# A change to a kernel

A Trainium2 kernel in raw Bass. Each change is traced through the code before it is run; then its result is given, and at the end why.

## The inputs

The reference program's inputs, by name, type and shape:

~~~text
x: float32 [3125, 256]
src: int32 [50000]
dst: int32 [50000]
edge_attr_64: float32 [50000, 64]
edge_weight: float32 [50000]
edge_weight_n2: float32 [50000]
L0_gnn_gamma: float32 [256]
L0_gnn_beta: float32 [256]
L0_gnn_W_in: float32 [256, 256]
L0_gnn_b_in: float32 [256]
L0_gnn_W_out: float32 [256, 256]
L0_gnn_b_out: float32 [256]
L0_gnn_W_x2i: float32 [512, 512]
L0_gnn_b_x2i: float32 [512]
L0_gnn_W_h2h: float32 [256, 512]
L1_gnn_Wl: float32 [3, 256, 256]
L1_gnn_bl: float32 [3, 256]
L1_gnn_Wr: float32 [3, 256, 256]
L1_gnn_We: float32 [3, 256, 64]
L1_gnn_be: float32 [3, 256]
L2_gnn_W_pre: float32 [256, 256]
L2_gnn_b_pre: float32 [256]
L2_gnn_W1: float32 [256, 256]
L2_gnn_b1: float32 [256]
L2_gnn_W2: float32 [256, 256]
L2_gnn_b2: float32 [256]
L2_gnn_W_post: float32 [256, 256]
L2_gnn_b_post: float32 [256]
L3_gnn_W: float32 [256, 256]
L3_gnn_b: float32 [256]
L3_gnn_gamma: float32 [256]
L3_gnn_beta: float32 [256]
~~~

## The kernel

This version passes the check below. Parts that the changes do not touch are left out, as marked.

~~~python
import math
from contextlib import ExitStack
import concourse.bass as bass
from concourse import mybir
F32 = mybir.dt.float32
F16 = mybir.dt.float16
BF16 = mybir.dt.bfloat16
I32 = mybir.dt.int32
U32 = mybir.dt.uint32
ALU = mybir.AluOpType
ACT = mybir.ActivationFunctionType
AX = mybir.AxisListType
P = 125
EPS = 1e-5
WIDE = 4
EC = 8
QUAD = 4
PIECES = 5
SUMS = 5
SC = 10
EXACT = 2048
def places(events):
    return {e: n + 1 for n, e in enumerate(events)}
def build_gnn(nc, x, src, dst, edge_attr, edge_w, edge_w2, gamma0, beta0, W_in, b_in, W_out, b_out, W_x2i, b_x2i,
              W_h2h, Wl, bl, Wr, We, be, W_pre, b_pre, W1, b1, W2, b2, W_post, b_post, W3, b3, gamma3, beta3, out):
    N, D = x.shape
    NT = N // P
    E, EA = edge_attr.shape
    ET = E // P
    CH = ET // EC
    AW = EA + 1
    COLS = WIDE * P
    LAYERS = Wl.shape[0]
    HALVES = D // 128
    RANGES = [(r * WIDE, min(WIDE, NT - r * WIDE)) for r in range(-(-NT // WIDE))]
    NR = len(RANGES)
    ROWS = NT // PIECES
    ZERO, REPEAT = 1000, 6
    SLAB = 128 * ZERO * REPEAT
    CELLS = -(-(N * N + QUAD * P) // SLAB) * SLAB
    in_mat = nc.dram_tensor("in_mat", [CELLS, 2], F32, kind="Internal").ap()
    out_mat = nc.dram_tensor("out_mat", [CELLS, 1], F32, kind="Internal").ap()
    count_mat = nc.dram_tensor("count_mat", [N, N], F16, kind="Internal").ap()
    sum_tab = [nc.dram_tensor(f"sum_tab{q}", [N + P, AW], F32, kind="Internal").ap() for q in range(SUMS)]
    attr_val = nc.dram_tensor("attr_val", [P, ET * AW], F32, kind="Internal").ap()
    sums_T = nc.dram_tensor("sums_T", [AW, N], F32, kind="Internal").ap()
    deg_rows = nc.dram_tensor("deg_rows", [2, N], F32, kind="Internal").ap()
    STEPS = [(0, r, m) for r in range(NR) for m in ("in", "out")] + [(p, r, "count") for p in range(1, 7) for r in range(NR)]
    LAST_OF = {}
    for m, (p, r, _) in enumerate(STEPS):
        LAST_OF[p, r] = m
    EPI = [(p, r) for p in range(7) for r in range(NR)]
    OUTS = {0: ["O"], 1: ["O"], 2: ["O"], 3: ["O", "O2"], 4: ["O"], 5: ["O", "O2"], 6: []}
    TRS = {0: ["T"], 1: ["T"], 2: ["T"], 3: ["T", "T2"], 4: [], 5: ["T2"], 6: []}
    AT = 3
    TR_AT = places(["w%d" % i for i in range(2 * LAYERS + LAYERS)] + [("feat", t) for t in range(NT)]
# ... lines 57 to 59 left out
    OUT_AT = places(["mean", "var"] + [("feat", t) for t in range(NT)]
                    + [(p, r, s, k) for p, r in EPI for s in OUTS[p] for k in range(RANGES[r][1])])
    NORM = [(p, r) for p, r in EPI if p in (0, 3, 5)]
    GATE_AT = places([(p, r, k) for p, r in NORM for k in range(RANGES[r][1])])
    NORM_AT = places(NORM + [("F", t) for t in range(NT)])
    NAT_AT = places([("feat", t) for t in range(NT)]
                    + [(p, r, k) for p, r in EPI if 1 <= p <= 5 for k in range(RANGES[r][1])])
    AGR_AT = places([(p, r) for p, r in EPI if p >= 4])
    LOAD = {}
# ... lines 69 to 77 left out
    ROW_AT = {}
# ... lines 79 to 83 left out
    with ExitStack() as ctx:
        def sb(name, shape, dt=F32):
            return ctx.enter_context(nc.sbuf_tensor(name, shape, dt))
        def sem(name):
            return ctx.enter_context(nc.semaphore(name))
        psum = ctx.enter_context(nc.psum_tensor("psum", [128, 8, 512], F32))
        X = sb("X", [128, NT * D])
        B = [sb(f"B{i}", [128, NT * D]) for i in range(3)]
        ring = sb("ring", [128, 5 * ROWS * COLS])
        agg = sb("agg", [128, 2, 2, COLS])
        xT = sb("xT", [128, 2, COLS])
        rowbuf = sb("rowbuf", [128, 4 * COLS])
        wl0 = sb("wl0", [128, 8 * 512])
        wl1 = sb("wl1", [128, LAYERS * 4 * D])
        wE = sb("wE", [AW, LAYERS * D])
        brow = sb("brow", [6, 2 * D])
        ident = sb("ident", [128, 128])
        ident16 = sb("ident16", [128, 128], F16)
        gate = sb("gate", [128, 2, 512])
        cols = sb("cols", [128, 6, 2])
        small = sb("small", [128, 320])
        nat = lambda t_: t_[0:P, :].rearrange("p (t f) -> p t f", t=NT)
        Xn, Bn = nat(X), [nat(b) for b in B]
        K = 7
# ... lines 108 to 115 left out
        w_pre, w_1, w_2, w_post = (w3(wl0, i * 512, 2, D) for i in range(4))
        w_3 = w3(wl0, 2048, 2, D)
        w_preT = w3(wl0, 2560, 2, D)
        w_fold = w_pre
        w_lT = [w3(wl1, (2 * l) * 512, 2, D) for l in range(LAYERS)]
        w_rT = [w3(wl1, (2 * l + 1) * 512, 2, D) for l in range(LAYERS)]
        bias_row = {"io": 0, "x2i": 1, 0: 2, 1: 3, 2: 4, "post": 5, "fold": 0}
        c_pre, c_1, c_2, c_3, c_gamma, c_beta = (cols[:, i, :] for i in range(6))
        so = [0]
        def tiny(n, parts=P):
            so[0] += n
            return small[0:parts, so[0] - n:so[0]]
        mv = tiny(2 * WIDE).rearrange("p (k c) -> p k c", c=2)
        bn6 = tiny(6 * WIDE).rearrange("p (k c) -> p k c", c=6)
        std, rstd = tiny(WIDE), tiny(WIDE)
# ... lines 131 to 136 left out
        top = tiny(2 * NR)
        low_, most, top1 = tiny(1), tiny(1), tiny(1)
        scale, unscale, power, unused = tiny(1, 128), tiny(1, 128), tiny(1, 128), tiny(1, 128)
        peak, power2 = tiny(2), tiny(2, 128)
        scale0 = tiny(2, 128)
        ROOM = 2.0 ** -max(0, math.ceil(math.log2(2 * E / 65504)))
        flag = tiny(1).bitcast(I32)
        at_sum_now = [tiny(SC).bitcast(U32) for _ in range(2)]
        mv3 = gate[:, 0, 0:4].rearrange("p (h c) -> p h c", c=2)
        std3, scale3, shift3 = gate[:, 0, 4:6], gate[:, 0, 6:8], gate[:, 0, 8:10]
        acc = lambda m: psum[:, 2 * (m % 2):2 * (m % 2) + 2, 0:COLS]
        trp = psum[:, 4:6, 0:512]
        outp = lambda n: psum[0:P, 6 + n % 2, :]
        ro = [0]
        def carve(n):
            ro[0] += n
            return ring[0:P, ro[0] - n:ro[0]]
# ... lines 154 to 195 left out
        def row_slots(m, j):
            r = STEPS[m][1]
            one = 2 * COLS if r < NR - 1 else 2 * RANGES[r][1] * P
            base = LOAD[False, m, j][0] * 2 * ROWS * COLS
            return ring[0:P, base:base + ROWS * one].rearrange("p (t x) -> p t x", t=ROWS)
        def slot(m, j, wide=False):
            p, r, what = STEPS[m]
            s, w = LOAD[wide, m, j][0], RANGES[r][1] * P
            if p and wide:
                a = ring[0:P, s * 2 * ROWS * COLS:s * 2 * ROWS * COLS + 2 * ROWS * w]
                return a.rearrange("p (t n c) -> p t n c", t=ROWS, c=2)
            if p == 0:
                a = row_slots(m, j)
                return a.rearrange("p t (n c) -> p t n c", c=2)[:, :, 0:w] if what == "in" else a[:, :, 0:w]
            base = s * ROWS * COLS
            return ring[0:P, base:base + ROWS * COLS].bitcast(F16)[:, 0:ROWS * w].rearrange("p (t n) -> p t n", t=ROWS)
        def split_slot(m, j):
            p, r, what = STEPS[m]
            w, a = RANGES[r][1] * P, row_slots(m, j)
            if what == "in":
                return a.bitcast(F16).rearrange("p t (n c) -> p t n c", c=4)[:, :, 0:w, 0:2]
            half = a.shape[2] // 2
            return a[:, :, half:half + w].bitcast(F16).rearrange("p t (c n) -> p t n c", c=2)
        names = ("zeros zero_in zero_out edges_in x_in w_in raw_in row_in mask_step masks prep edges_ready bcast cell_T eq_ready "
                 "sums_done vals_ready at_ready eq_step in_done out_sc_done sc_at w2_in link_s tr_done tr_read "
                 "out_done out_read agg_ready piece_used gates gate_used nat_ready agr_ready mv_ready std_ready norm_ready ident16_ready "
                 "ones_ready stat count_copied tab_in deg_step deg_rows_out outT_ready fin_ready y_stored "
                 "zero_sum ocol count_max flag_ready split_hi split_lo scale_ready wE_ready max_ready w_step feat_hi feat_split hi_ready lo_ready scale0_ready peak_ready row_used").split()
        S = {n: sem(n) for n in names}
        row_in = [sem(f"row_in{k}") for k in range(2 * ROWS)]
        count_stored = [sem(f"count_stored{h}") for h in range(2)]
        attr_stored = [sem(f"attr_stored{h}") for h in range(2)]
        attr_in = [sem(f"attr_in{h}") for h in range(2)]
        sc_in = [sem(f"sc_in{h}") for h in range(2)]
# ... lines 230 to 274 left out
        def ahead(work, m, j):
            n = m * PIECES + j
            for k in ([0, 1] if n == 0 else [n + 1]):
                if n < 2 * NR * PIECES and k < 2 * NR * PIECES:
                    work(*divmod(k, PIECES))
        SRC = {1: Xn, 2: Bn[0], 3: Bn[1], 4: Bn[0], 5: Bn[1], 6: Bn[0]}
        block = ctx.enter_context(nc.Block())
        Z_IN, Z_OUT = 2 * CELLS // SLAB, CELLS // SLAB
        @block.sync
        def _(sp):
            for a, b in ((src_i, src), (dst_i, dst), (w_e1, edge_w), (w_e2, edge_w2)):
                sp.dma_start(a, b.rearrange("(p t) -> p t", p=P)).then_inc(S["edges_in"], 16)
            sp.dma_start(Xn, x.rearrange("(t p) f -> p t f", p=P)).then_inc(S["x_in"], 16)
            sp.dma_start(gamma_b, gamma0.unsqueeze(0).to_broadcast([P, D])).then_inc(S["x_in"], 16)
            sp.dma_start(beta_b, beta0.unsqueeze(0).to_broadcast([P, D])).then_inc(S["x_in"], 16)
            for a, w in ((w_io[:, :, 0:D], W_in), (w_io[:, :, D:2 * D], W_out), (w_x2i, W_x2i), (w_h2h, W_h2h)):
                sp.dma_start(a, wv(w)).then_inc(S["w_in"], 16)
            for l in range(LAYERS):
                sp.dma_start(raw_l[:, l], wv(Wl[l])).then_inc(S["raw_in"], 16)
                sp.dma_start(raw_r[:, l], wv(Wr[l])).then_inc(S["raw_in"], 16)
                sp.dma_start(raw_e[:, l], wv(We[l])).then_inc(S["raw_in"], 16)
            r1 = lambda v: v.unsqueeze(0)
            for a, v in ((brow[0:1, 0:D], b_in), (brow[0:1, D:2 * D], b_out), (brow[1:2, :], b_x2i),
                         (brow[2:3, 0:D], bl[0]), (brow[3:4, 0:D], bl[1]), (brow[4:5, 0:D], bl[2]), (brow[5:6, 0:D], b_post)):
                if a.shape[1] == D and v is b_in:
                    sp.wait_ge(S["ones_ready"], 2)
                sp.dma_start(a, r1(v)).then_inc(S["w_in"], 16)
            sp.dma_start(wE[EA:AW, :], be.rearrange("(a l) d -> a (l d)", a=1)).then_inc(S["w_in"], 16)
            def chunk(c, h, first):
                if not first:
                    sp.wait_ge(S["sums_done"], c - 1)
                sp.dma_start(attr[h][:, :, 0:EA], edge_attr_v[:, bass.ds(EC * c, EC), :]).then_inc(attr_in[h], 16)
            sp.wait_ge(S["prep"], 3)
# ... lines 308 to 312 left out
            def load_tables():
                for q in range(SUMS):
                    sp.wait_ge(sc_done[q], 16 * ET // SUMS)
                for q in range(SUMS):
                    sp.dma_start(tab[q], sum_tab[q][0:N, :].rearrange("(t p) a -> p t a", p=P)).then_inc(S["tab_in"], 16)
# ... lines 318 to 370 left out
            def end(wide):
                for t in range(NT):
                    sp.wait_ge(S["norm_ready"], NORM_AT["F", t])
                    sp.dma_start(out[t * P:(t + 1) * P, :], Xn[:, t]).then_inc(S["y_stored"], 16)
                sp.wait_ge(S["y_stored"], 16 * NT)
# ... lines 376 to 391 left out
            def chunk(c, h, first):
                turn = pool.to_reg(c * 5 + 5)
                done = [pool.to_reg(c * (16 * EC) + 16 * k) for k in range(0, EC, QUAD)]
                pool.wait_ge(S["masks"], 3)
                pool.wait_ge(S["at_ready"], turn)
                for quad in range(EC // QUAD):
                    for s, mat, at, v in (("in_done", in_mat, at_in, val_in[h]),
                                          ("out_sc_done", out_mat, at_out, val_out[h].unsqueeze(2))):
                        if quad or h or not first:
                            pool.wait_ge(S["masks"], 3)
                            pool.wait_ge(S[s], done[quad])
                        for k in range(QUAD * quad, QUAD * quad + QUAD):
                            pool.indirect_dma_start(out=mat, out_offset=bass.IndirectOffsetOnAxis(ap=at[h][:, k:k + 1], axis=0),
                                                    in_=v[:, k], in_offset=None, compute_op=ALU.add).then_inc(S[s], 16)
# ... lines 406 to 440 left out
        def _(act):
# ... lines 442 to 466 left out
            def spread(c):
                now = bass.ds(EC * c, EC)
                act.activation(cell_b, cell_in[:, now].unsqueeze(2).to_broadcast([P, EC, P]), ACT.Copy).then_inc(S["bcast"], 1)
                act.activation(dst_b, dst_f[:, now].unsqueeze(2).to_broadcast([P, EC, P]), ACT.Copy).then_inc(S["bcast"], 1)
            def chunk(c, h, first, last=False):
                if not last:
                    act.wait_ge(S["cell_T"], c + 1)
                    spread(c + 1)
                act.wait_ge(S["sums_done"], c + 1)
                if not first:
                    act.wait_ge(attr_stored[h], (c - h) * 8)
                act.activation(val_attr[h].rearrange("p (b k n) -> p b k n", b=2, k=4), sum_attr, ACT.Copy).then_inc(S["vals_ready"], 1)
                act.wait_ge(S["vals_ready"], c + 1)
                act.dma_start(attr_val[:, bass.ds(c * (EC * AW), EC * AW)], val_attr[h]).then_inc(attr_stored[h], 16)
# ... lines 481 to 497 left out
                def landed_(i_):
                    act.wait_ge(row_in[(n % 2) * ROWS + i_], 16 * (n // 2 + 1))
                def count(i_):
                    landed_(i_)
                    act.activation(count_s[:, q % 2, i_, 0:w], slot(m, j)[:, i_, :, 0], ACT.Copy).then_inc(S["count_copied"], 1)
# ... lines 503 to 514 left out
            def piece(m, j, wide):
                ahead(high_parts, m, j)
            def evac_T(p, r, s, to, col=None):
                w = RANGES[r][1] * P
                act.wait_ge(S["tr_done"], TR_AT[p, r, s])
                if col is None:
                    act.activation(to[:, :, 0:w], trp[:, :, 0:w], ACT.Copy).then_inc(S["tr_read"], 1)
                else:
                    act.activation(to[:, 0, 0:w], trp[:, 0, 0:w], ACT.Identity, bias=col[:, 0:1])
                    act.activation(to[:, 1, 0:w], trp[:, 1, 0:w], ACT.Identity, bias=col[:, 1:2]).then_inc(S["tr_read"], 1)
            def stage(p, r, s, wide):
# ... lines 526 to 542 left out
                if s == "O" and p <= 5:
                    for k in range(nt):
# ... lines 545 to 551 left out
                        if p == 0:
                            act.activation(gate[0:P, k % 2, 0:D], o[:, 0:D], ACT.Sigmoid)
                            act.activation(gate[0:P, k % 2, D:2 * D], o[:, D:2 * D], ACT.Tanh).then_inc(S["gates"], 1)
                        elif p in (3, 5):
                            act.activation(gate[0:P, k % 2, 0:D], o[:, 0:D], ACT.Relu if p == 3 else ACT.Copy).then_inc(S["gates"], 1)
                        elif p in (1, 2):
                            act.activation(Bn[p - 1][:, t0 + k], o[:, 0:D], ACT.Relu).then_inc(S["nat_ready"], 1)
                        else:
                            act.activation(Bn[1][:, t0 + k], o[:, 0:D], ACT.Copy, scale=dinv[:, t0 + k:t0 + k + 1]).then_inc(S["nat_ready"], 1)
                if s == "N" and p in (0, 3, 5):
                    act.wait_ge(S["mv_ready"], NORM_AT[p, r])
# ... lines 563 to 565 left out
                if s == "O2" and p in (3, 5):
                    for k in range(nt):
                        n = OUT_AT[p, r, "O2", k]
                        act.wait_ge(S["out_done"], n)
                        act.activation(Bn[0][:, t0 + k], outp(n)[:, 0:D], ACT.Copy, scale=dinv[:, t0 + k:t0 + k + 1]).then_inc(S["nat_ready"], 1)
            def degrees():
                for r, (t0, nt) in enumerate(RANGES):
                    act.wait_ge(S["tr_done"], TR_AT["sums", r])
                    act.activation(sumsT_s[:, t0 * P:(t0 + nt) * P], trp[0:AW, r % 2, 0:nt * P], ACT.Copy).then_inc(S["tr_read"], 1)
                act.wait_ge(S["deg_step"], SUMS)
                act.activation(root, deg, ACT.Sqrt, bias=1.0).then_inc(S["stat"], 1)
            def begin(p, wide):
                if p == 2:
                    act.wait_ge(S["tr_done"], TR_AT["W_pre"])
                    act.activation(w_preT, trp[:, :, 0:D], ACT.Copy).then_inc(S["tr_read"], 1)
                    act.wait_ge(S["tr_done"], TR_AT["fold"])
                    act.activation(brow[0:1, 0:D], trp[0:1, 0, D:2 * D], ACT.Copy)
                    act.activation(w_fold, trp[:, :, 0:D], ACT.Copy).then_inc(S["tr_read"], 1)
                if wide:
                    return
                if p == 1:
                    act.wait_ge(S["norm_ready"], NORM_AT[0, NR - 1])
                else:
                    act.wait_ge(S["nat_ready"], NAT_AT[p - 1, NR - 1, RANGES[-1][1] - 1])
                act.wait_ge(S["scale_ready"], p)
                act.wait_ge(S["piece_used"], (7 * (p - 1) + 14) * PIECES)
                for j in range(PIECES):
                    now = slice(j * ROWS, (j + 1) * ROWS)
                    act.activation(parts[:, 0, now], SRC[p][:, now], ACT.Copy, scale=scale[0:P, :]).then_inc(S["split_hi"], 1)
            def end(wide):
                finish_layer3()
            def finish_layer3():
                act.wait_ge(S["fin_ready"], 1)
                act.activation(std3, mv3[:, :, 1], ACT.Sqrt, bias=eps).then_inc(S["fin_ready"], 1)
                act.wait_ge(S["fin_ready"], 3)
                for r, (t0, nt) in enumerate(RANGES):
                    for hh in range(2):
                        v = outT[:, hh, t0 * P:(t0 + nt) * P]
                        last = act.activation(v, v, ACT.Relu, bias=shift3[:, hh:hh + 1], scale=scale3[:, hh:hh + 1])
                    last.then_inc(S["outT_ready"], 1)
                for r, (t0, nt) in enumerate(RANGES):
                    act.wait_ge(S["mv_ready"], len(NORM) + r + 1)
                    act.activation(std[:, 0:nt], mv[:, 0:nt, 1], ACT.Sqrt, bias=eps[0:P, :]).then_inc(S["std_ready"], 1)
            for q in range(SUMS):
                half = (N + P) * AW // P // 2
                act.dma_start(sum_tab[q].rearrange("(p a) b -> p (a b)", p=P).rearrange("p (k a) -> p k a", k=2),
                              zero_block[0:P, 0:half].unsqueeze(1).to_broadcast([P, 2, half])).then_inc(S["zero_sum"], 16)
            act.wait_ge(S["scale0_ready"], 1)
            for n in range(2 * PIECES):
                if n >= 2:
                    act.wait_ge(S["feat_split"], n - 1)
                b, g = divmod(n, PIECES)
                act.activation(hi_tmp[n % 2], Bn[b][:, g * ROWS:(g + 1) * ROWS], ACT.Copy, scale=scale0[0:P, 0:1]).then_inc(S["feat_hi"], 1)
            run_schedule(act, piece, stage, degrees=degrees, begin=begin, end=end)
        @block.tensor
        def _(pe):
# ... lines 622 to 624 left out
            for i_ in range(2 * LAYERS):
# ... lines 626 to 628 left out
                for k in range(2):
                    for o in range(2):
                        last = pe.transpose(trp[:, i_ % 2, k * D + o * 128:k * D + (o + 1) * 128], raw[:, o, k * 128:(k + 1) * 128], ident[:, :])
                last.then_inc(S["tr_done"], 1)
            for l in range(LAYERS):
                pe.wait_ge(S["tr_read"], 2 * LAYERS + l - 1)
                for o in range(2):
                    last = pe.transpose(trp[0:EA, l % 2, o * 128:(o + 1) * 128], raw_e[:, l, o, :], ident[:, :])
                last.then_inc(S["tr_done"], 1)
            pe.wait_ge(S["ones_ready"], 1)
            pe.wait_ge(S["x_in"], 48)
            for t in range(NT):
                last = pe.matmul(outp(0)[:, 0:D], ones, Xn[:, t], start=t == 0, stop=t == NT - 1)
            last.then_inc(S["out_done"], 1)
            pe.wait_ge(S["ones_ready"], 3)
            for t in range(NT):
                last = pe.matmul(outp(1)[:, 0:D], ones, Bn[1][:, t], start=t == 0, stop=t == NT - 1)
            last.then_inc(S["out_done"], 1)
            pe.wait_ge(S["stat"], 3)
            pe.wait_ge(S["w_in"], 16 * 12)
            for t in range(NT + 1):
                if t < NT:
                    if t < 2:
                        pe.wait_ge(S["tr_read"], 3 * LAYERS)
                    else:
                        pe.wait_ge(S["tr_read"], TR_AT["feat", t - 2])
                    for hh in range(2):
                        last = pe.transpose(trp[:, t % 2, hh * P:(hh + 1) * P], Bn[2][:, t, hh * 128:(hh + 1) * 128], ident[0:P, 0:P])
                    last.then_inc(S["tr_done"], 1)
                if t:
                    u = t - 1
                    pe.wait_ge(S["tr_read"], TR_AT["feat", u])
                    if u >= 2:
                        pe.wait_ge(S["out_read"], u - 1)
                    for hh in range(2):
                        pe.matmul(outp(u), hT(u)[:, hh], w_io[:, hh], start=hh == 0, stop=False)
                    pe.matmul(outp(u), ident[0:6, 0:1].to_broadcast([6, P]), brow[:, :], start=False, stop=True).then_inc(S["out_done"], 1)
            pe.wait_ge(S["out_read"], NT)
            def chunk(c, h, first):
                pe.wait_ge(S["bcast"], c * 2 + 2)
                if h or not first:
                    pe.wait_ge(S["eq_ready"], c)
                    pe.wait_ge(S["eq_step"], c * K)
                for k in range(EC):
                    pe.transpose(cellT[:, k // 4, k % 4], cell_b[:, k], ident[0:P, 0:P])
                for k in range(EC):
                    last = pe.transpose(dstT[:, k // 4, k % 4], dst_b[:, k], ident[0:P, 0:P])
                last.then_inc(S["cell_T"], 1)
                if not first:
                    pe.wait_ge(S["at_ready"], (c - 1) * 5)
                for a in range(EC):
                    q = a // QUAD * QUAD
                    if a == q:
                        pe.wait_ge(S["eq_step"], c * K + 1 + a // QUAD)
                    for b in range(q, q + QUAD):
                        n = 10 if b < a else 9
                        pe.matmul(sum_w[h][:, a, 0:n], same_cell[:, b, a - q], weights[:, bass.ds(EC * c + b, 1), 0:n],
                                  start=(a == 0 and b == 0), stop=False, skip_group_check=True)
                pe.wait_ge(S["eq_ready"], c + 1)
                pe.wait_ge(attr_in[h], (c + (2 - h)) * 8)
                if h or not first:
                    pe.wait_ge(S["vals_ready"], c)
                for k in range(EC):
                    pe.matmul(sum_attr[:, k // 4, k % 4], same_dst[:, k], attr[h][:, k], start=(k % 4 == 0), stop=True, skip_group_check=True)
                pe.wait_ge(S["eq_step"], c * K + 4)
                for k in range(EC):
                    pe.matmul(sum_w[h][:, k, 9:10], before_cell[:, k], weights[:, 0, 0:1], start=False, stop=True, skip_group_check=True)
                    last = pe.matmul(n_dst[h][:, k:k + 1], before_dst[:, k], weights[:, 0, 0:1], start=False, stop=True, skip_group_check=True)
                last.then_inc(S["sums_done"], 1)
# ... lines 698 to 766 left out
            def transposes(p, r, s, from_):
                t0, nt = RANGES[r]
                pe.wait_ge(S["tr_read"], TR_AT[p, r, s] - 1)
                for hh in range(2):
                    for k in range(nt):
                        last = pe.transpose(trp[:, hh, k * P:(k + 1) * P], from_[:, t0 + k, hh * 128:(hh + 1) * 128], ident[0:P, 0:P])
                last.then_inc(S["tr_done"], 1)
            def stage(p, r, s, wide):
# ... lines 775 to 782 left out
                if s in OUTS[p]:
# ... lines 784 to 811 left out
                    for k in range(nt):
                        n = OUT_AT[p, r, s, k]
                        wait_out(n)
                        o = outp(n)[:, 0:n_out]
                        for q, (a, wt) in enumerate(ops):
                            last = pe.matmul(o, a[:, k * P:(k + 1) * P], wt, start=q == 0, stop=bias is None and q == len(ops) - 1)
                        if bias is not None:
                            b = bias_row[bias]
                            last = pe.matmul(o, ident[0:6, b:b + 1].to_broadcast([6, P]), brow[:, 0:n_out], start=False, stop=True)
                        last.then_inc(S["out_done"], 1)
            readers = {}
            for (p_, r_, s_, k_) in [e for e in OUT_AT if isinstance(e, tuple) and len(e) == 4]:
                n_ = OUT_AT[p_, r_, s_, k_]
                readers[n_] = ("gates", GATE_AT[p_, r_, k_]) if s_ == "O" and p_ in (0, 3, 5) else ("nat_ready", NAT_AT[p_, r_, k_])
            def wait_out(n):
                if n - 2 in readers:
                    s_, v_ = readers[n - 2]
                    pe.wait_ge(S[s_], v_)
            def degrees():
                for r, (t0, nt) in enumerate(RANGES):
# ... lines 832 to 834 left out
                    for k in range(nt):
                        last = pe.transpose(trp[0:AW, r % 2, k * P:(k + 1) * P], tab[0][:, t0 + k], ident[0:P, 0:P])
                    last.then_inc(S["tr_done"], 1)
                pe.wait_ge(S["deg_step"], SUMS + 3)
                pe.wait_ge(S["tr_read"], TR_AT["sums", NR - 1])
                pe.transpose(trp[0:NT, 0, 0:P], inv_deg, ident[0:P, 0:P])
                pe.transpose(trp[0:NT, 1, 0:P], dinv, ident[0:P, 0:P]).then_inc(S["tr_done"], 1)
                pe.wait_ge(S["tr_read"], TR_AT["deg"])
                pe.wait_ge(S["deg_step"], SUMS + 4)
                pe.transpose(trp[0:1, 0, 0:P], top1, ident[0:P, 0:P]).then_inc(S["tr_done"], 1)
            def begin(p, wide):
                if p == 1:
                    return
                if p == 2:
                    pe.wait_ge(S["tr_read"], TR_AT["W_pre"] - 1)
                    pe.wait_ge(S["w2_in"], 16 * 5)
                    pe.wait_ge(S["ocol"], 16 * 6)
                    for a in range(2):
                        for b in range(2):
                            last = pe.transpose(trp[:, b, a * 128:(a + 1) * 128], w_pre[:, a, b * 128:(b + 1) * 128], ident[:, :])
                    last.then_inc(S["tr_done"], 1)
                    pe.wait_ge(S["tr_read"], TR_AT["W_pre"])
                    for a in range(2):
                        for b in range(2):
                            pe.matmul(trp[:, a, 0:D], w_preT[:, b, a * 128:(a + 1) * 128], w_1[:, b], start=b == 0, stop=b == 1)
                    for b in range(2):
                        last = pe.matmul(trp[0:1, 0, D:2 * D], c_pre[:, b:b + 1], w_1[:, b], start=b == 0, stop=b == 1)
                    last.then_inc(S["tr_done"], 1)
                pe.wait_ge(S["tr_read"], TR_AT["M", p, 0] - 1)
                pe.wait_ge(S["max_ready"], p - 1)
                pe.transpose(trp[0:1, 0, 0:P], top1, ident[0:P, 0:P]).then_inc(S["tr_done"], 1)
                pe.wait_ge(S["tr_read"], TR_AT["M", p, 0])
                pe.matmul(trp[:, 1, 0:1], ident[0:1, 0:1].to_broadcast([1, 128]), most[0:1, :], start=True, stop=True).then_inc(S["tr_done"], 1)
            def end(wide):
                finish_layer3()
            def finish_layer3():
                for t in range(NT):
                    r = t // WIDE
                    pe.wait_ge(S["outT_ready"], r + 1)
                    if t < 2:
                        pe.wait_ge(S["tr_read"], TR_AT["F", 0] - 1)
                    else:
                        pe.wait_ge(S["gate_used"], len(GATE_AT) + t - 1)
                    for hh in range(2):
                        last = pe.transpose(trp[0:P, t % 2, hh * 128:(hh + 1) * 128], outT[:, hh, t * P:(t + 1) * P], ident[:, :])
                    last.then_inc(S["tr_done"], 1)
            run_schedule(pe, piece, stage, degrees=degrees, begin=begin, end=end)
        @block.vector
        def _(dve):
            links = [0]
            def link(ins):
                links[0] += 1
                ins.then_inc(S["link_s"], 1)
                dve.wait_ge(S["link_s"], links[0])
            dve.memset(zero_block, 0.0).then_inc(S["zeros"], 1)
            dve.memset(ones, 1.0).then_inc(S["ones_ready"], 1)
            dve.memset(eps, EPS)
            dve.memset(brow[:, :], 0.0).then_inc(S["ones_ready"], 1)
            dve.memset(weights, 0.0).then_inc(S["w_step"], 1)
            dve.wait_ge(S["w_step"], 1)
# ... lines 895 to 906 left out
            for part in range(3):
                for w_e, col in ((w_e1, 3 + part), (w_e2, 6 + part)):
                    dve.tensor_copy(weights[:, :, col], w_e).then_inc(S["w_step"], 1)
                dve.wait_ge(S["w_step"], step + 2)
                if part < 2:
                    for w_e, col in ((w_e1, 3 + part), (w_e2, 6 + part)):
                        dve.tensor_tensor(w_e, w_e, weights[:, :, col], ALU.subtract).then_inc(S["w_step"], 1)
                    dve.wait_ge(S["w_step"], step + 4)
                step += 4
            dve.wait_ge(S["prep"], 5)
            dve.scalar_tensor_tensor(out=cell_in, in0=src_f, scalar=float(N), in1=dst_f, op0=ALU.mult, op1=ALU.add).then_inc(S["prep"], 1)
            dve.scalar_tensor_tensor(out=cell_out, in0=dst_f, scalar=float(N), in1=src_f, op0=ALU.mult, op1=ALU.add).then_inc(S["prep"], 1)
            dve.wait_ge(S["prep"], 7)
            dve.wait_ge(S["masks"], 3)
            for d, k, base in ((dump_in, cell_in, N * N), (dump_out, cell_out, N * N), (dump_dst, dst_f, N)):
                dve.tensor_scalar(d, k, -1.0, float(base), ALU.mult, ALU.add).then_inc(S["prep"], 1)
            dve.wait_ge(S["prep"], 10)
            for d in (dump_in, dump_out):
                for q in range(QUAD):
                    dq = d.rearrange("p (t q) -> p t q", q=QUAD)[:, :, q]
                    dve.tensor_scalar(dq, dq, own, float(P * q), ALU.add, ALU.add).then_inc(S["prep"], 1)
            dve.tensor_scalar(dump_dst, dump_dst, own, None, ALU.add).then_inc(S["prep"], 1)
            dve.wait_ge(S["prep"], 11 + 2 * QUAD)
            over = lambda v: v.unsqueeze(1).to_broadcast([P, NT, D])
            dve.wait_ge(S["out_done"], 1)
            link(dve.tensor_scalar(mean_b, outp(0)[:, 0:D], 1.0 / N, None, ALU.mult))
            link(dve.tensor_tensor(Bn[2], Xn, over(mean_b), ALU.subtract))
            dve.wait_ge(S["tr_done"], 3 * LAYERS)
            dve.tensor_tensor(Bn[1], Bn[2], Bn[2], ALU.mult).then_inc(S["ones_ready"], 1)
            dve.wait_ge(S["out_done"], 2)
            dve.tensor_scalar(var_b, outp(1)[:, 0:D], 1.0 / N, None, ALU.mult).then_inc(S["stat"], 1)
            dve.wait_ge(S["stat"], 2)
            link(dve.reciprocal(mean_b, var_b))
            link(dve.tensor_tensor(mean_b, mean_b, gamma_b, ALU.mult))
            link(dve.tensor_tensor(Bn[2], Bn[2], over(mean_b), ALU.mult))
            dve.tensor_tensor(Bn[2], Bn[2], over(beta_b), ALU.add).then_inc(S["stat"], 1)
            dve.wait_ge(S["stat"], 3)
            def feature_peaks(g):
                dve.wait_ge(S["nat_ready"], NAT_AT["feat", (g + 1) * ROWS - 1])
                dve.wait_ge(S["out_read"], (g + 1) * ROWS)
                for b in range(2):
                    v = Bn[b][:, g * ROWS:(g + 1) * ROWS]
                    dve.tensor_reduce(peaks_f[:, 0, g, b:b + 1], v, AX.XY, ALU.max)
                    last = dve.tensor_reduce(peaks_f[:, 1, g, b:b + 1], v, AX.XY, ALU.min)
                link(last)
# ... lines 952 to 954 left out
            def chunk(c, h, first):
                now = bass.ds(EC * c, EC)
                dve.wait_ge(S["cell_T"], c + 1)
                if h or not first:
                    dve.wait_ge(S["sums_done"], c)
                for q in range(EC // QUAD):
                    own_cell = cell_in[:, bass.ds(EC * c + QUAD * q, QUAD)].unsqueeze(2).unsqueeze(3).to_broadcast([P, QUAD, QUAD, P])
                    dve.tensor_tensor(same_cell[:, QUAD * q:QUAD * q + QUAD], cellT[:, q].unsqueeze(1).to_broadcast([P, QUAD, QUAD, P]),
                                      own_cell, ALU.is_equal).then_inc(S["eq_step"], 1)
                dve.tensor_tensor(same_dst.rearrange("p (b k) n -> p b k n", b=2), dstT,
                                  dst_f[:, now].rearrange("p (b k) -> p b k", b=2).unsqueeze(3).to_broadcast([P, 2, 4, P]),
                                  ALU.is_equal).then_inc(S["eq_ready"], 1)
                dve.wait_ge(S["eq_step"], c * K + 2)
                own_tile = same_cell.rearrange("p (q k) j n -> p q (k j) n", q=2)[:, :, 0:QUAD * QUAD:QUAD + 1]
                dve.tensor_tensor(before_cell.rearrange("p (q k) n -> p q k n", q=2), own_tile,
                                  upper.unsqueeze(1).unsqueeze(1).to_broadcast([P, 2, QUAD, P]), ALU.mult).then_inc(S["eq_step"], 1)
                dve.wait_ge(S["eq_ready"], c + 1)
                dve.tensor_tensor(before_dst, same_dst, upper.unsqueeze(1).to_broadcast([P, EC, P]), ALU.mult).then_inc(S["eq_step"], 1)
                dve.wait_ge(S["sums_done"], c + 1)
                n_cell = sum_w[h][:, :, 9]
                dve.scalar_tensor_tensor(out=go_in, in0=n_cell, scalar=1.0, in1=dump_in[:, now], op0=ALU.min, op1=ALU.mult).then_inc(S["eq_step"], 1)
                dve.scalar_tensor_tensor(out=go_out, in0=n_cell, scalar=1.0, in1=dump_out[:, now], op0=ALU.min, op1=ALU.mult).then_inc(S["eq_step"], 1)
                dve.scalar_tensor_tensor(out=go_dst, in0=n_dst[h], scalar=1.0, in1=dump_dst[:, now], op0=ALU.min, op1=ALU.mult).then_inc(S["eq_step"], 1)
                if not first:
                    dve.wait_ge(S["in_done"], (c - 1) * (16 * EC))
                    dve.wait_ge(S["out_sc_done"], (c - 1) * (16 * EC))
                dve.tensor_reduce(val_in[h], sum_w[h][:, :, 0:6].rearrange("p k (c i) -> p k c i", i=3), AX.X, ALU.add).then_inc(S["at_ready"], 1)
                dve.tensor_reduce(val_out[h], sum_w[h][:, :, 6:9], AX.X, ALU.add).then_inc(S["at_ready"], 1)
                dve.wait_ge(S["eq_step"], c * K + 7)
                dve.tensor_tensor(at_in[h], go_in, cell_in[:, now], ALU.add).then_inc(S["at_ready"], 1)
                dve.tensor_tensor(at_out[h], go_out, cell_out[:, now], ALU.add).then_inc(S["at_ready"], 1)
                dve.tensor_tensor(at_sum[:, now], go_dst, dst_f[:, now], ALU.add).then_inc(S["at_ready"], 1)
                dve.wait_ge(S["at_ready"], c * 5 + 5)
# ... lines 988 to 995 left out
            dve.tensor_reduce(peak[:, 1:2], st6_all[0:P, 4 * PIECES:4 * PIECES + 4], AX.X, ALU.max).then_inc(S["peak_ready"], 1)
            dve.wait_ge(S["tr_done"], TR_AT["peak"])
            dve.tensor_reduce(power2[0:1, :], trp[0:1, 0:2, 0:P], AX.X, ALU.max).then_inc(S["tr_read"], 1)
            dve.wait_ge(S["tr_done"], TR_AT["peak2"])
            dve.tensor_scalar(power2, trp[:, 0, 0:2], 2.0 ** -60, 2.0 ** 60, ALU.max, ALU.min).then_inc(S["tr_read"], 1)
# ... lines 1001 to 1006 left out
            dve.sem_inc(S["scale0_ready"], 1)
# ... lines 1008 to 1013 left out
                dve.tensor_copy(halves[b][:, now, :, 0], hi_tmp[n % 2]).then_inc(S["feat_split"], 1)
            def low_parts(m, j):
                what = STEPS[m][2]
                values = slot(m, j)[:, :, :, 1] if what == "in" else slot(m, j)
                parts_ = split_slot(m, j)
                for i_ in range(ROWS):
                    dve.wait_ge(S["hi_ready"], m * NT + j * ROWS + i_ + 1)
                    dve.scalar_tensor_tensor(out=parts_[:, i_, :, 1], in0=values[:, i_], scalar=scale0[0:P, 1:2], in1=parts_[:, i_, :, 0],
                                             op0=ALU.mult, op1=ALU.subtract).then_inc(S["lo_ready"], 1)
# ... lines 1023 to 1080 left out
            def degrees():
                dve.wait_ge(S["tab_in"], 16 * SUMS)
                for q in range(1, SUMS):
                    dve.tensor_tensor(tab[0], tab[0], tab[q], ALU.add).then_inc(S["deg_step"], 1)
                    dve.wait_ge(S["deg_step"], q)
                dve.tensor_copy(deg, tab[0][:, :, EA]).then_inc(S["deg_step"], 1)
# ... lines 1087 to 1091 left out
                dve.reciprocal(dinv, root).then_inc(S["deg_step"], 1)
                dve.wait_ge(S["tr_done"], TR_AT["deg"])
                dve.tensor_copy(degT_s[:, :, 0:P], trp[0:NT, 0:2, 0:P]).then_inc(S["tr_read"], 1)
                dve.tensor_reduce(top1, top_count, AX.X, ALU.max).then_inc(S["deg_step"], 1)
                dve.wait_ge(S["tr_done"], TR_AT["most"])
                link(dve.tensor_reduce(most[0:1, :], trp[0:1, 0, 0:P], AX.X, ALU.max))
                dve.tensor_copy(flag[0:1, :], most[0:1, :]).then_inc(S["flag_ready"], 1)
                dve.sem_inc(S["tr_read"], 1)
            def piece(m, j, wide):
                p, r, what = STEPS[m]
                ahead(low_parts, m, j)
                if what == "in":
                    q = (m // 2) * PIECES + j
                    dve.wait_ge(S["count_copied"], (q + 1) * ROWS)
                    dve.tensor_reduce(top_count[:, q:q + 1], count_s[:, q % 2, :, 0:RANGES[r][1] * P], AX.XY, ALU.max).then_inc(S["count_max"], 1)
            def begin(p, wide):
                if p > 1:
                    dve.tensor_reduce(top1, top, AX.X, ALU.max).then_inc(S["max_ready"], 1)
                    dve.wait_ge(S["tr_done"], TR_AT["M", p, 0])
                    dve.tensor_reduce(most[0:1, :], trp[0:1, 0, 0:P], AX.X, ALU.max).then_inc(S["tr_read"], 1)
                    dve.wait_ge(S["tr_done"], TR_AT["M", p, 1])
                    dve.tensor_scalar(power, trp[:, 1, 0:1], 2.0 ** -60, 2.0 ** 60, ALU.max, ALU.min).then_inc(S["tr_read"], 1)
                    dve.wait_ge(S["tr_read"], TR_AT["M", p, 1])
                    bits = power.bitcast(I32)
                    link(dve.tensor_scalar(bits, bits, 0x7F800000, None, ALU.bitwise_and))
                    inv = (unused if wide else scale)
                    link(dve.tensor_scalar(inv.bitcast(I32), bits, -1.0, float(254 << 23), ALU.mult, ALU.add))
                    link(dve.tensor_scalar(inv, inv, 2.0 ** 14, None, ALU.mult))
                    dve.tensor_scalar(unused if wide else unscale, power, 2.0 ** -14, None, ALU.mult).then_inc(S["scale_ready"], 1)
                elif wide:
                    dve.memset(scale, 1.0)
                    dve.memset(unscale, 1.0).then_inc(S["scale_ready"], 1)
                else:
                    dve.memset(scale, 1024.0)
                    dve.memset(unscale, 1.0 / 1024.0).then_inc(S["scale_ready"], 1)
                dve.wait_ge(S["scale_ready"], p)
                if p <= LAYERS:
                    dve.tensor_scalar(wE_s, wE[:, (p - 1) * D:p * D], scale[0:AW, :], None, ALU.mult).then_inc(S["wE_ready"], 1)
                if wide:
                    return
                for j in range(PIECES):
                    now = slice(j * ROWS, (j + 1) * ROWS)
                    f2 = lambda v: v.rearrange("p t f -> p (t f)")
                    dve.wait_ge(S["split_hi"], (p - 1) * PIECES + j + 1)
                    dve.scalar_tensor_tensor(out=f2(parts[:, 1, now]), in0=f2(SRC[p][:, now]), scalar=scale[0:P, :], in1=f2(parts[:, 0, now]),
                                             op0=ALU.mult, op1=ALU.subtract).then_inc(S["split_lo"], 1)
            def finish_layer3():
                for hh in range(2):
# ... lines 1140 to 1160 left out
            def begin_(p, wide):
                if p == 1:
                    if at_branch[0] is None:
                        at_branch[0] = links[0]
                    links[0] = at_branch[0]
                begin(p, wide)
            run_schedule(dve, piece, stage, finish, degrees, begin_, lambda wide: finish_layer3())
_INS = ['x', 'src', 'dst', 'edge_attr_64', 'edge_weight', 'edge_weight_n2', 'L0_gnn_gamma', 'L0_gnn_beta', 'L0_gnn_W_in',
# ... lines 1169 to 1171 left out
def kernel(**inputs):
# ... lines 1173 to 1178 left out
    for name in _INS:
        a = _np.ascontiguousarray(inputs[name])
        arrays[f"in_{name}"] = a
        args.append(nc.dram_tensor(f"in_{name}", a.shape, _mybir.dt.from_np(a.dtype), kind="ExternalInput").ap())
    out = nc.dram_tensor("out_0", arrays["in_x"].shape, F32, kind="ExternalOutput").ap()
# ... lines 1184 to 1187 left out
~~~

## The check

Each version is built for the chip and then run in the instruction-level simulator with its race detector on. The run must end, and the outputs must be finite and agree with the reference within bounds. A version can fail by a data race, a semaphore race, a deadlock, NaN or inf, wrong values, a read of memory that it has not written, or a refusal by the build. The simulator fills memory that was never written with NaN and refuses most reads of bytes that still belong to an earlier tile.

## Change 1, to the kernel above

~~~diff
--- before.py
+++ after.py
@@ -96,7 +96,7 @@
         wl0 = sb("wl0", [128, 8 * 512])
         wl1 = sb("wl1", [128, LAYERS * 4 * D])
         wE = sb("wE", [AW, LAYERS * D])
-        brow = sb("brow", [6, 2 * D])
+        brow = sb("brow", [96, 2 * D])
         ident = sb("ident", [128, 128])
         ident16 = sb("ident16", [128, 128], F16)
         gate = sb("gate", [128, 2, 512])
@@ -121,6 +121,7 @@
         w_rT = [w3(wl1, (2 * l + 1) * 512, 2, D) for l in range(LAYERS)]
         bias_row = {"io": 0, "x2i": 1, 0: 2, 1: 3, 2: 4, "post": 5, "fold": 0}
         c_pre, c_1, c_2, c_3, c_gamma, c_beta = (cols[:, i, :] for i in range(6))
+        bias16 = brow[:, :].bitcast(BF16)[:, 0:2 * D]
         so = [0]
         def tiny(n, parts=P):
             so[0] += n
@@ -140,6 +141,7 @@
         peak, power2 = tiny(2), tiny(2, 128)
         scale0 = tiny(2, 128)
         ROOM = 2.0 ** -max(0, math.ceil(math.log2(2 * E / 65504)))
+        pick = tiny(3, 96).bitcast(BF16)
         flag = tiny(1).bitcast(I32)
         at_sum_now = [tiny(SC).bitcast(U32) for _ in range(2)]
         mv3 = gate[:, 0, 0:4].rearrange("p (h c) -> p h c", c=2)
@@ -220,7 +222,7 @@
                  "sums_done vals_ready at_ready eq_step in_done out_sc_done sc_at w2_in link_s tr_done tr_read "
                  "out_done out_read agg_ready piece_used gates gate_used nat_ready agr_ready mv_ready std_ready norm_ready ident16_ready "
                  "ones_ready stat count_copied tab_in deg_step deg_rows_out outT_ready fin_ready y_stored "
-                 "zero_sum ocol count_max flag_ready split_hi split_lo scale_ready wE_ready max_ready w_step feat_hi feat_split hi_ready lo_ready scale0_ready peak_ready row_used").split()
+                 "zero_sum ocol count_max flag_ready split_hi split_lo scale_ready wE_ready max_ready w_step feat_hi feat_split hi_ready lo_ready scale0_ready peak_ready row_used bias_ready").split()
         S = {n: sem(n) for n in names}
         row_in = [sem(f"row_in{k}") for k in range(2 * ROWS)]
         count_stored = [sem(f"count_stored{h}") for h in range(2)]
@@ -294,11 +296,12 @@
                 sp.dma_start(raw_r[:, l], wv(Wr[l])).then_inc(S["raw_in"], 16)
                 sp.dma_start(raw_e[:, l], wv(We[l])).then_inc(S["raw_in"], 16)
             r1 = lambda v: v.unsqueeze(0)
-            for a, v in ((brow[0:1, 0:D], b_in), (brow[0:1, D:2 * D], b_out), (brow[1:2, :], b_x2i),
-                         (brow[2:3, 0:D], bl[0]), (brow[3:4, 0:D], bl[1]), (brow[4:5, 0:D], bl[2]), (brow[5:6, 0:D], b_post)):
-                if a.shape[1] == D and v is b_in:
-                    sp.wait_ge(S["ones_ready"], 2)
-                sp.dma_start(a, r1(v)).then_inc(S["w_in"], 16)
+            sp.wait_ge(S["ones_ready"], 2)
+            for q in (0, 32, 64):
+                row = lambda b: brow[q + b:q + b + 1, 0:D]
+                for a, v in ((row(0), b_in), (brow[q:q + 1, D:2 * D], b_out), (brow[q + 1:q + 2, :], b_x2i),
+                             (row(2), bl[0]), (row(3), bl[1]), (row(4), bl[2]), (row(5), b_post)):
+                    sp.dma_start(a, r1(v)).then_inc(S["w_in"], 16)
             sp.dma_start(wE[EA:AW, :], be.rearrange("(a l) d -> a (l d)", a=1)).then_inc(S["w_in"], 16)
             def chunk(c, h, first):
                 if not first:
@@ -579,7 +582,6 @@
                     act.wait_ge(S["tr_done"], TR_AT["W_pre"])
                     act.activation(w_preT, trp[:, :, 0:D], ACT.Copy).then_inc(S["tr_read"], 1)
                     act.wait_ge(S["tr_done"], TR_AT["fold"])
-                    act.activation(brow[0:1, 0:D], trp[0:1, 0, D:2 * D], ACT.Copy)
                     act.activation(w_fold, trp[:, :, 0:D], ACT.Copy).then_inc(S["tr_read"], 1)
                 if wide:
                     return
@@ -645,7 +647,8 @@
                 last = pe.matmul(outp(1)[:, 0:D], ones, Bn[1][:, t], start=t == 0, stop=t == NT - 1)
             last.then_inc(S["out_done"], 1)
             pe.wait_ge(S["stat"], 3)
-            pe.wait_ge(S["w_in"], 16 * 12)
+            pe.wait_ge(S["w_in"], 16 * 26)
+            pe.wait_ge(S["bias_ready"], 1)
             for t in range(NT + 1):
                 if t < NT:
                     if t < 2:
@@ -662,7 +665,7 @@
                         pe.wait_ge(S["out_read"], u - 1)
                     for hh in range(2):
                         pe.matmul(outp(u), hT(u)[:, hh], w_io[:, hh], start=hh == 0, stop=False)
-                    pe.matmul(outp(u), ident[0:6, 0:1].to_broadcast([6, P]), brow[:, :], start=False, stop=True).then_inc(S["out_done"], 1)
+                    pe.matmul(outp(u), pick[:, 0:1].to_broadcast([96, P]), bias16[:, :], start=False, stop=True).then_inc(S["out_done"], 1)
             pe.wait_ge(S["out_read"], NT)
             def chunk(c, h, first):
                 pe.wait_ge(S["bcast"], c * 2 + 2)
@@ -817,7 +820,7 @@
                             last = pe.matmul(o, a[:, k * P:(k + 1) * P], wt, start=q == 0, stop=bias is None and q == len(ops) - 1)
                         if bias is not None:
                             b = bias_row[bias]
-                            last = pe.matmul(o, ident[0:6, b:b + 1].to_broadcast([6, P]), brow[:, 0:n_out], start=False, stop=True)
+                            last = pe.matmul(o, pick[:, b:b + 1].to_broadcast([96, P]), bias16[:, 0:n_out], start=False, stop=True)
                         last.then_inc(S["out_done"], 1)
             readers = {}
             for (p_, r_, s_, k_) in [e for e in OUT_AT if isinstance(e, tuple) and len(e) == 4]:
@@ -858,8 +861,9 @@
                         for b in range(2):
                             pe.matmul(trp[:, a, 0:D], w_preT[:, b, a * 128:(a + 1) * 128], w_1[:, b], start=b == 0, stop=b == 1)
                     for b in range(2):
-                        last = pe.matmul(trp[0:1, 0, D:2 * D], c_pre[:, b:b + 1], w_1[:, b], start=b == 0, stop=b == 1)
+                        last = pe.matmul(trp[0:96, 0, D:2 * D], c_pre[:, b:b + 1].to_broadcast([128, 96]), w_1[:, b], start=b == 0, stop=b == 1)
                     last.then_inc(S["tr_done"], 1)
+                    pe.wait_ge(S["bias_ready"], 2)
                 pe.wait_ge(S["tr_read"], TR_AT["M", p, 0] - 1)
                 pe.wait_ge(S["max_ready"], p - 1)
                 pe.transpose(trp[0:1, 0, 0:P], top1, ident[0:P, 0:P]).then_inc(S["tr_done"], 1)
@@ -927,6 +931,18 @@
                     dve.tensor_scalar(dq, dq, own, float(P * q), ALU.add, ALU.add).then_inc(S["prep"], 1)
             dve.tensor_scalar(dump_dst, dump_dst, own, None, ALU.add).then_inc(S["prep"], 1)
             dve.wait_ge(S["prep"], 11 + 2 * QUAD)
+            dve.wait_ge(S["w_in"], 16 * 26)
+            part16 = [B[0][0:96, k * D:(k + 1) * D].bitcast(BF16) for k in range(3)]
+            rest, pick_f = B[0][0:96, 3 * D:5 * D], B[0][0:96, 5 * D:5 * D + 6]
+            link(dve.tensor_copy(part16[0], brow[:, :]))
+            link(dve.tensor_tensor(rest, brow[:, :], part16[0], ALU.subtract))
+            link(dve.tensor_copy(part16[1], rest))
+            link(dve.tensor_tensor(rest, rest, part16[1], ALU.subtract))
+            link(dve.tensor_copy(part16[2], rest))
+            for k in range(3):
+                dve.tensor_copy(bias16[32 * k:32 * k + 32, :], part16[k][32 * k:32 * k + 32, :])
+            link(dve.tensor_tensor(pick_f, ident[0:96, 0:6], ident[0:96, 32:38], ALU.add))
+            dve.tensor_tensor(pick, pick_f, ident[0:96, 64:70], ALU.add).then_inc(S["bias_ready"], 1)
             over = lambda v: v.unsqueeze(1).to_broadcast([P, NT, D])
             dve.wait_ge(S["out_done"], 1)
             link(dve.tensor_scalar(mean_b, outp(0)[:, 0:D], 1.0 / N, None, ALU.mult))
@@ -1105,6 +1121,17 @@
                     dve.wait_ge(S["count_copied"], (q + 1) * ROWS)
                     dve.tensor_reduce(top_count[:, q:q + 1], count_s[:, q % 2, :, 0:RANGES[r][1] * P], AX.XY, ALU.max).then_inc(S["count_max"], 1)
             def begin(p, wide):
+                if p == 2:
+                    v, rest2 = trp[0:96, 0, D:2 * D], gate[0:96, 1, D:2 * D]
+                    a16 = [gate[0:96, 1, k * 128:(k + 1) * 128].bitcast(BF16) for k in range(2)]
+                    dve.wait_ge(S["tr_done"], TR_AT["fold"])
+                    link(dve.tensor_copy(a16[0], v))
+                    link(dve.tensor_tensor(rest2, v, a16[0], ALU.subtract))
+                    link(dve.tensor_copy(a16[1], rest2))
+                    link(dve.tensor_tensor(rest2, rest2, a16[1], ALU.subtract))
+                    dve.tensor_copy(bias16[0:1, 0:D], a16[0][0:1, :])
+                    dve.tensor_copy(bias16[32:33, 0:D], a16[1][32:33, :])
+                    dve.tensor_copy(bias16[64:65, 0:D], rest2[64:65, :]).then_inc(S["bias_ready"], 1)
                 if p > 1:
                     dve.tensor_reduce(top1, top, AX.X, ALU.max).then_inc(S["max_ready"], 1)
                     dve.wait_ge(S["tr_done"], TR_AT["M", p, 0])
~~~

### Trace

1. Hunks in order.
 - `brow` goes from 6 to 96 partitions, same row length.
 - `bias16` is a BF16 view of the first 2*D halfwords of each `brow` row.
 - `pick` takes 3 words of `small`.
 - Semaphore `bias_ready` is added.
 - sync now loads the seven bias vectors at rows 0, 32 and 64, counted on `w_in`.
 - ACT loses its copy of the folded bias from `trp[0:1, 0, D:2 * D]`.
 - PE waits `w_in` 16*26 and `bias_ready` 1, and both bias matmuls take `pick` and `bias16`.
 - The fold matmul writes 96 partitions of `trp` bank 0, and PE then waits `bias_ready` 2.
 - DVE gains an early split block using `B[0]`, and a block in `begin(2)` that reads `trp` and uses `gate` slot 1.

2. Sizes. The `wl0` slices of 512 = 2*D give D = 256. A `brow` row is 512 fp32 = 2048 bytes, reserved on all partitions either way, so there is no growth. `bias16` is 512 BF16 = bytes 0 to 1023, over fp32 columns 0 to 255. `pick` is 3 words = 6 BF16 columns, matching bias rows 0 to 5. The total of `small` against 320 cannot be formed, because lines 131 to 136 are left out.

3. Is 16*26 the right count? `w_in` receives 4 weight loads, 3*7 = 21 bias loads and 1 load into `wE`: 26 in all, against 4+7+1 = 12 before. Full completion of every load is required, and a target equal to the full total cannot be met early. `row` reads `q` inside the same trip, so rows 0-5, 32-37 and 64-69 are filled. The loads follow `sp.wait_ge(S["ones_ready"], 2)`, and the DVE increment to 2 sits on `dve.memset(brow[:, :], 0.0)`, which now covers 96 rows. All other rows are therefore zero, not NaN.

4. Can the new DVE wait on `w_in` hang? sync issues those 26 loads behind only `ones_ready` 2, which DVE raises at its start. PE waits `bias_ready` 1 after `stat` 3; DVE raises `bias_ready` before `stat` and needs nothing from PE in between. No cycle forms.

5. Early split arithmetic. `part16[0]` is 256 words read as 512 BF16, the shape of `brow`. The chain hi, rest, mid, rest, lo is linked at every step, so each read follows its writer's completion, as the Trainium skill on the Vector engine demands for same-engine read after write. The last reader of fp32 `brow` is linked before `bias16` overwrites those bytes. The three copies use partitions 0:32, 32:64 and 64:96 on both sides. Three BF16 parts carry about 24 bits, so the sum of rows b, 32+b and 64+b recovers the bias.

6. `pick`. For column j, `ident` gives ones at partitions j, 32+j and 64+j after the two adds. All inputs start at partition 0, `pick_f` is linked, and the increment is on the last write. The `bias16` copies carry no increment, but precede the linked `pick_f` on the in-order DVE queue. The printed wait `dve.wait_ge(S["masks"], 3)` comes earlier; the writer of `ident` is left out, so its exact count is not guessed.

7. Does `B[0]` hold anything live at that time? Columns 0 to 5*D+5 are overwritten. Features write `Bn[0]` later, and PE feature bias matmuls wait for `bias_ready` 1, so that later write is ordered through `out_done`. Aliases in lines 108 to 115 and 154 to 195 (`raw_l`, `gamma_b` and others) are left out; no printed line places one in `B[0]`.

8. Matmul legality. `pick[:, b:b + 1]` broadcast is [96, 125] BF16, and `bias16` is [96, 512] BF16: both contract over 96 partitions from 0 and write one fp32 bank of 512. Inputs share a dtype and the group still accumulates in fp32. In the fold, `c_pre[:, b:b + 1].to_broadcast([128, 96])` against `w_1[:, b]` gives [96, 256] in fp32 columns 256 to 511 of psum bank 4. Its start clears bits after the group in columns 0 to 255 has ended, and data there stays.

9. `begin(2)` values and write ordering. Each row of `v` is the same folded bias. Row 0 takes hi, row 32 mid, row 64 the rest cast to BF16. All links precede the reads. The earlier PE readers of `bias16` come before the fold matmul in PE order, and DVE waits `TR_AT["fold"]`, so overwriting row 0 is safe. PE waits `bias_ready` 2 before any p = 2 bias use. That also keeps the next `trp` transpose behind DVE's reads. Both branches run this block before the `wide` return, so counts agree.

10. `gate` slot 1. Its printed writers run at p = 0, 3 and 5. The p = 0 consumers are on DVE before `begin(2)`, and a p = 3 gate write follows PE output issued after `bias_ready` 2. No clash appears in printed lines.

11. Who else touches bank 4 while DVE reads `v`? PE raises `tr_done` to `TR_AT["fold"]` once. ACT then runs `act.activation(w_fold, trp[:, :, 0:D], ACT.Copy)`, reading banks 4 and 5 on 128 partitions. DVE waits the same value and runs `tensor_copy(a16[0], v)` and `tensor_tensor(rest2, v, a16[0], ...)`, reading bank 4 on partitions 0 to 95. Is one held behind the other? ACT's `tr_read` increment is not waited for by DVE before `v` is read; DVE's links and `bias_ready` are not waited for by ACT. `bias_ready` 2 is a PE wait only. Nothing orders the pair.

12. Are disjoint columns or read-only access enough? The Trainium skill on PSUM says that a ScalarE read with a VectorE read in one bank and quadrant raises the collision even at disjoint columns, and that readers mostly get wrong data. Columns 0-255 and 256-511 share the 2 KiB bank in quadrants 0 to 2. Before the change ACT did both reads itself, one after the other.

13. How likely is the overlap? ACT has just evacuated `W_pre` and is parked on fold. DVE has only p = 1 leftovers, then this block, while PE does transposes and fold matmuls. Both are likely released by the same increment. In the printed `chunk`, ACT reads `sum_attr` beside DVE's `sum_w` reads; their bank assignments are left out and excuse nothing here.

14. Weighing. Counts, split arithmetic, shapes and waits close; hidden aliases of `B[0]` and the room in `small` remain open. The fault that follows from printed lines is the unordered ACT and DVE access to psum bank 4 after fold. Some doubt stays on whether the detector reports a pair of reads. The forecast is a PSUM bank conflict, reported as a data race.

Verdict before the run: it fails with a data race (chance of passing: 39 in 100).

### Result

The version failed with a data race.

~~~text
PsumBankConflict: PSUM bank conflict (core 0): Activation READ(psum) and the earlier DVE READ(psum) both use PSUM bank 4, partitions 0-31, and nothing orders them: the earlier instruction is DVE instruction #1388 and engine Activation is only synchronized with DVE instructions through #1381.
Prior Instruction I-21053 : DVE TensorCopy wait:S[tr_done]>=61 out=[dt.bfloat16@gate_set+1024:[[2048, 96], [1, 256]]] in=[dt.float32@psum_set+2304:[[4096, 96], [1, 256]]]  update:S[link_s]++1
Current Instruction I-4490 : ACT Activation wait:S[tr_done]>=61 out=[dt.float32@wl0_set:[[4096, 128], [1, 512]]] in=[dt.float32@psum_set+2048:[[4096, 128], [512, 2], [1, 256]], 0, 1, 0] func=ActivationFunctionType.Copy  update:S[tr_read]++1
~~~

## Trying a fix

Step 11 found it: DVE's `tensor_copy(a16[0], v)` and ACT's `w_fold` copy both start on `tr_done` 61 and read bank 4. A repair can order them; a DVE wait on ACT's existing `tr_read` increment at `TR_AT["fold"]` does so without a new semaphore.

~~~diff
--- before.py
+++ after.py
@@ -1126,4 +1126,5 @@
                     a16 = [gate[0:96, 1, k * 128:(k + 1) * 128].bitcast(BF16) for k in range(2)]
                     dve.wait_ge(S["tr_done"], TR_AT["fold"])
+                    dve.wait_ge(S["tr_read"], TR_AT["fold"])
                     link(dve.tensor_copy(a16[0], v))
                     link(dve.tensor_tensor(rest2, v, a16[0], ALU.subtract))
~~~

ACT finishes both banks before DVE touches `v`, and PE keeps off `trp` until `bias_ready` 2, so no tick of `tr_read` can pass early. DVE already waited indirectly for this ACT increment through `TR_AT["M", p, 0]`, and ACT's copy to `w_fold` itself waits only for `tr_done` at `TR_AT["fold"]`, which PE raises before it waits for `bias_ready` 2, so no new cycle is expected. What remains is a fault behind the first one, in the later `gate` reuse or the left-out schedule; that weighs less than the closed race. Chance of passing: 85 in 100.

The patched version passed the check.

The run confirms that DVE's reads of `v` are now ordered after ACT's copy to `w_fold`; the patched version was not run on a chip. The patch cures the fault. It gives up only the overlap of that copy with DVE's split, and leaves the older `tr_done` wait redundant. That `TR_AT["M", p, 0]` follows directly after `TR_AT["fold"]`, as the forecast assumes, rests on left-out lines.

## Why change 1 failed

The deciding rule is on the PSUM page of the Trainium skill: ScalarE and VectorE reads of one bank and quadrant at the same time collide even at disjoint columns, raise an error, and mostly return wrong data. Before the change the order of ACT's own queue kept the two reads apart; moving one to DVE lost that. On a chip the fault is met when the two reads overlap in time; the version was not run on one.

The trace in hindsight. The forecast was right. Step 11 decided it, and step 12 rightly refused disjoint columns and read-only access as an excuse.

One false step is 4, "needs nothing from PE in between": between `bias_ready` and `stat` 3 DVE waits for `out_done` 1 and 2 and `tr_done` 3*LAYERS. PE issues all of those before its own `bias_ready` wait, so the finding of no cycle holds.

The result settles step 14's doubt: the detector does report two reads. Steps 2, 6, 7, 10 and 13 leaned partly on left-out lines; the patched version keeps that code and passes, so the `B[0]` and `small` doubts close for the check.

To carry over. When a read or write of PSUM moves to another engine, check that it is ordered against every access, reads included, that the other engines make to the same bank and quadrants. One producer semaphore that releases both engines gives no such order.
